# A change to a kernel

A Trainium2 kernel in raw Bass. Each change is traced through the code before it is run; then its result is given, and at the end why.

## The inputs

From the reference program:

~~~python
kernel_name = 'mk_prb_d2_jaxref_r8_25bf72'
~~~

The reference program's inputs, by name, type and shape:

~~~text
L0_attn_x: float32 [4, 256, 512]
L0_attn_Win: float32 [64, 512]
L0_attn_bin: float32 [64]
L0_attn_ln1_w: float32 [4, 64]
L0_attn_ln1_b: float32 [4, 64]
L0_attn_phz_re: float32 [4, 64]
L0_attn_phz_im: float32 [4, 64]
L0_attn_lc_re: float32 [4, 64]
L0_attn_lc_im: float32 [4, 64]
L0_attn_sc_lin: float32 [4, 64]
L0_attn_ln2_w: float32 [4, 64]
L0_attn_ln2_b: float32 [4, 64]
L0_attn_W1: float32 [4, 256, 64]
L0_attn_b1: float32 [4, 256]
L0_attn_W2: float32 [4, 64, 256]
L0_attn_b2: float32 [4, 64]
L0_attn_lnl_w: float32 [64]
L0_attn_lnl_b: float32 [64]
L0_attn_Wout: float32 [512, 64]
L0_attn_bout: float32 [512]
L0_ffn_gate_t: int32 [1792, 512]
L0_ffn_up_t: int32 [1792, 512]
L0_ffn_down_t: int32 [512, 1792]
L0_ffn_gate_s: float32 [1792]
L0_ffn_up_s: float32 [1792]
L0_ffn_down_s: float32 [512]
L1_attn_mask: int32 [512, 512]
L1_attn_weight: float32 [512, 512]
L1_attn_bias: float32 [512]
L1_ffn_U1: float32 [512, 128]
L1_ffn_V1: float32 [128, 2752]
L1_ffn_U2: float32 [1376, 128]
L1_ffn_V2: float32 [128, 512]
L1_ffn_b1: float32 [2752]
L1_ffn_b2: float32 [512]
~~~

## The kernel

This version passes the check below. Parts that the changes do not touch are left out, as marked.

~~~python
from contextlib import ExitStack
import concourse.bass as bass
from concourse import mybir
# ... lines 4 to 9 stand in the diff
AX = mybir.AxisListType
P = 128
NTOK, D = 1024, 512
NBLK = 2
BT = NTOK // NBLK
TPB = BT // P
KT = D // P
SEQ = 256
SPB = BT // SEQ
DEPTH, DIM, DFF = 4, 64, 256
FH = DFF // P
FF = 1792
FT = FF // P
# ... lines 23 to 28 stand in the diff
UNITS = 3
FIRST = 2
RING = 6
DPIECES = 4
# ... lines 33 to 37 left out
def columns(parts):
    at, n = {}, 0
    for name, width in parts:
        at[name] = n
        n += width
    return at, n
EARLY_AT, N_EARLY = columns(EARLY)
LATE_AT, N_LATE = columns(LATE)
# ... lines 46 to 49 left out
def dense_order():
# ... lines 51 to 60 left out
    hidden = [("hidden", 1, i) for i in range(IT)]
    dense += hidden[:2] + [("attn", 1, 0)] + hidden[2:]
    dense += [("attn", 1, 1), ("hidden_end", 1), ("attn", 1, 2), ("zcopy", 1), ("attn", 1, 3)]
    dense += [("out", 1, t) for t in range(TPB)]
    return dense
# ... lines 66 to 73 stand in the diff
            + [[("norm", layer, b, t)] for t in range(TPB)])
def build_order():
    dense = dense_order()
    after = [[] for _ in dense]
    def place(slots, jobs):
        assert len(slots) == len(jobs)
        for at, job in zip(slots, jobs):
            after[int(at)].append((at, job))
    place(LOAD_AT, [[("load", i)] for i in range(2, len(CODE_LOADS))])
    place(GROW_AT, [[("grow", i)] for i in range(EARLY_GROWTHS, GROWTHS)] + [[("seed", 3)], [("turn",)]])
# ... lines 84 to 92 stand in the diff
    place(U1_CAST_AT, [[("cast", "U1", 0)]])
    place(V1_AT, [[("cast", "V1", i)] for i in range(len(V1_CHUNKS))])
# ... lines 95 to 102 left out
    order = []
# ... lines 104 to 109 left out
    for step, rest in zip(dense, after):
        order.append(step)
        for _, job in sorted(rest, key=lambda r: r[0]):
            order += job
    return order
# ... lines 115 to 123 stand in the diff
ROOTN = 16
GROWTHS = SEQ.bit_length() - 1
LAG = 3
CODE_LOADS = (("gate", 2, 6), ("up", 2, 6), ("gate", 6, 14), ("up", 6, 14), ("down", 0, 7), ("down", 7, 14))
U1_AT = 85
LOAD_AT = (1.8, 1.9, 15.7, 12.9)
GROW_AT = (0, 0, 0, 0, 0.6, 0.8)
# ... lines 131 to 137 stand in the diff
XBIAS_AT = (22.6, 29.3)
MASK_AT = (33.1, 37.8, 39.5, 41.3, 42.4)
# ... lines 140 to 146 stand in the diff
YBIAS_AT = ((99.7, 103.0, 104.8, 108.7), (111.4, 116.1, 128.2, 128.7))
V2_AT = (88.4,)
def place_psum(order):
    where, turns, n = {}, [0] * (RING + 2), 0
    open_bank = None
    def take(key, bank=None):
        nonlocal n
        if bank is None:
            n += n % RING == open_bank
            bank = n % RING
            n += 1
        turns[bank] += 1
        where[key] = (bank, turns[bank])
    for f in range(FIRST):
        for kind in ("gate", "up"):
            take((kind, 0, f))
    for step in order:
        kind = step[0]
        if kind in ("gate", "up") and step[1] == 0 and step[2] < FIRST:
# ... lines 166 to 172 stand in the diff
            if step[3] == 0:
                take(key)
            open_bank = where[key][0] if step[3] < DPIECES - 1 else None
        elif kind == "w1":
            for half in range(FH):
                take((*step, half))
        elif kind == "hidden":
            take(("hgate", *step[1:]))
# ... lines 181 to 186 left out
def two_layers(nc: bass.Bass, x, gate, up, down, mask, weight, v1, u2, u1, v2, params, params2, wide64,
               rows, rows64, out):
    order = build_order()
# ... lines 190 to 195 left out
    with ExitStack() as ctx:
        def sb(name, shape, dt=F32, at=ctx):
            return at.enter_context(nc.sbuf_tensor(name, shape, dt))
        def sem(name):
            return ctx.enter_context(nc.semaphore(name))
        def overlay(first, second):
            size = lambda group: sum(w * (2 if dt == F16 else 4) for _, w, dt in group)
            small, large = sorted((first, second), key=size)
            with ExitStack() as s:
                tiles = {n: s.enter_context(nc.sbuf_tensor(n, [P, w], dt)) for n, w, dt in small}
            tiles |= {n: ctx.enter_context(nc.sbuf_tensor(n, [P, w], dt)) for n, w, dt in large}
            return tiles
        X = sb("X", [P, NTOK // P, D])
        XN = sb("XN", [P, TPB, D])
        stage = sb("stage", [P, NSTAGE, D], I32)
# ... lines 211 to 224 stand in the diff
                     [("yh1", KT * BT, F32R), ("yl1", KT * BT, F32R),
                      ("acth", UNITS * BT, F32R), ("actl", UNITS * BT, F32R)])
        r3 = overlay([("downw", FT * D, F16)],
                     [("V2h", D, F32R), ("V2l", D, F32R), ("zh", BT, F32R), ("zl", BT, F32R),
                      ("bias", 2 * D, F32)])
# ... lines 230 to 237 stand in the diff
                     [("Wh", KT * D, F32R), ("Wl", KT * D, F32R)])
        U1h, U1l = sb("U1h", [P, KT * RANK], F32R), sb("U1l", [P, KT * RANK], F32R)
        silu = sb("silu", [P, UNITS, BT])
        hid = sb("hid", [P, UNITS, BT])
        tmp = sb("tmp", [P, D])
# ... lines 243 to 246 left out
        sq = [sb(f"sq{b}", [P, TPB, DIM + 1]) for b in range(NBLK)]
        wsum = sb("wsum", [P, DEPTH * FH])
# ... lines 249 to 253 left out
        rad = sb("rad", [P, DEPTH])
        warm = sb("warm", [P, 1])
# ... lines 256 to 262 stand in the diff
        yl = [tile(r0, "yl0", KT), tile(r2, "yl1", KT)]
        codes = {"gate": tile(r1, "gatew", FT), "up": tile(r1, "upw", FT), "down": tile(r3, "downw", FT)}
# ... lines 265 to 274 stand in the diff
        turned = r4["turned"][:].rearrange("p (e l t) -> p e l t", e=2, l=DEPTH)
        prod = r4["prod"][:].rearrange("p (l a t c) -> p l a t c", l=DEPTH, a=2, c=2)
# ... lines 277 to 282 left out
        def col(name, i=0, n=1):
            tile, at = (early, EARLY_AT[name]) if name in EARLY_AT else (late, LATE_AT[name])
            return tile[:, at + i:at + i + n]
        ident, twocentre = col("ident", 0, P), col("twocentre", 0, DIM)
        winT = col("win", 0, KT * DIM).rearrange("p (k d) -> p k d", k=KT)
        w2T = col("w2", 0, DEPTH * FH * DIM).rearrange("p (l h d) -> p l h d", l=DEPTH, h=FH)
# ... lines 289 to 295 stand in the diff
        stage_in = [sem(f"stage_in{i}") for i in range(NSTAGE)]
        full = [sem(f"psum_full{i}") for i in range(RING + 2)]
        dve_chain, pool_chain = sem("dve_chain"), sem("pool_chain")
        xn_ready = sem("xn_ready")
        xt_hi, xt_lo = sem("xt_hi"), sem("xt_lo")
# ... lines 301 to 311 left out
        h_full = [sem(f"h_full{b}") for b in range(NBLK)]
        ln_ready = [sem(f"ln_ready{b}") for b in range(NBLK)]
        y_ready = [sem(f"y_ready{b}") for b in range(NBLK)]
        z_ready = [sem(f"z_ready{b}") for b in range(NBLK)]
        ff_ready = [sem(f"ff_ready{b}") for b in range(NBLK)]
# ... lines 317 to 323 stand in the diff
        wo_added = [sem(f"wo_added{b}") for b in range(NBLK)]
        act_used = sem("act_used")
# ... lines 326 to 332 stand in the diff
        def wait_full(eng, key):
            bank, turn = psum_at[key]
            eng.wait_ge(full[bank], turn)
        def released(key):
# ... lines 337 to 347 stand in the diff
                "up": lambda: (hid_ready, unit(b, rest[0]) + 1),
                "down": lambda: (down_read, at),
# ... lines 350 to 357 left out
        def wait_bank(pe, key):
            bank, turn = psum_at[key]
            if turn > 1:
                pe.wait_ge(*released(tenant[bank, turn - 1]))
        def bank_of(key):
            return banks[psum_at[key][0]]
# ... lines 364 to 386 left out
        ln_count = 2 * DEPTH + 1
# ... lines 388 to 397 left out
        def _(sp):
# ... lines 399 to 436 left out
            sp.dma_start(bias, rows[2:4].partition_broadcast(P)).then_inc(bias_in, 16)
            for t in range(NTOK // P):
                sp.wait_ge(out_ready, t + 1)
                c = slice(0, D // 2) if t == NTOK // P - 1 else slice(0, D)
                sp.dma_start(out[t][:, c], X[:, t, c]).then_inc(out_done, 16)
# ... lines 442 to 444 left out
        def _(pe):
            def transpose_tile(key, ready, count):
                wait_bank(pe, key)
                pe.wait_ge(ready, count)
                for k in range(KT):
                    mm = pe.transpose(bank_of(key)[:, k * P:(k + 1) * P],
                                      XN[:, key[2], k * P:(k + 1) * P], ident)
                mm.then_inc(full_of(key), 1)
# ... lines 453 to 456 left out
            def low_rank_down(b, i):
                n = unit1(b, i)
                pe.wait_ge(hid_lo, n + 1)
# ... lines 460 to 466 stand in the diff
                    pe.wait_ge(part_lo, general.index(("U2", i * RANK // D)) + 1)
                K, c = rows_of(i), slice(i * RANK, (i + 1) * RANK)
                mm = three_passes(banks[RING][:], [w[0:K, c] for w in split["U2"]],
# ... lines 470 to 477 stand in the diff
                for k in range(KT):
                    w = codes[kind][:, f, k * P:(k + 1) * P]
                    pe.matmul(bank_of(key)[:, c], w, xh[b][:, k, c], start=(k == 0), stop=False)
# ... lines 481 to 487 stand in the diff
            pe.wait_ge(prm_in, 16)
            for step in order:
                kind = step[0]
                if kind in ("xt", "yt"):
                    if step[0:2] == ("xt", 1):
                        transpose_tile(step, xn_act, step[2] + 1)
                    else:
                        layer = 0 if kind == "xt" else 1
# ... lines 496 to 526 stand in the diff
                    pe.wait_ge(low_ready[b], l + 1)
                    pe.wait_ge(part_lo, general.index(("W1", ((l + 1) * DFF - 1) // D)) + 1)
                    for half in range(FH):
# ... lines 530 to 533 left out
                        pe.matmul(bank_of(key)[:], W1l[:, c], xs[b], start=False,
                                  stop=True).then_inc(full_of(key), 1)
# ... lines 536 to 548 stand in the diff
                    wait_bank(pe, step)
                    pe.wait_ge(low_ready[b], DEPTH + 1)
# ... lines 551 to 555 left out
                elif kind == "first":
# ... lines 557 to 560 left out
                    pe.wait_ge(xt_lo, t + 1)
                    for kind in ("gate", "up"):
                        wait_codes(pe, kind, f)
                        mm = gate_up((kind, 0, f), slice(t * P, (t + 1) * P), f)
                        if t == TPB - 1:
                            mm.then_inc(full_of((kind, 0, f)), 1)
                elif kind in ("gate", "up") and (step[1] > 0 or step[2] >= FIRST):
# ... lines 568 to 570 left out
                    pe.wait_ge(xt_lo, TPB * (b + 1))
# ... lines 572 to 640 left out
        def _(act):
            def hidden_hi(n):
# ... lines 643 to 647 left out
                else:
                    b, i = divmod(n - NBLK * FT, IT)
                    K = rows_of(i)
                    if i >= UNITS:
                        act.wait_ge(act_used, b * (IT - 1) + i - UNITS + 1)
                    act.activation(acth[0:K, n % UNITS, :], hid[0:K, n % UNITS, :],
                                   ACT.Copy).then_inc(hid_hi, 1)
            act.dma_start(X[:, 0, D // 2:D], x[0][:, D // 2:D]).then_inc(x0_in, 16)
# ... lines 656 to 660 left out
            for step in order:
                kind = step[0]
                if kind == "norm" and step[1:3] == (0, 1):
                    t = step[3]
                    act.wait_ge(nmr_ready, 1)
                    wait_full(act, ("xt", 0, t))
                    act.activation(XN[:, t, :], X[:, TPB + t, :], ACT.Identity, bias=nmr[:, 1, t:t + 1],
                                   scale=root[NBLK][:, t:t + 1]).then_inc(xn_act, 1)
                elif kind == "xt":
                    _, b, t = step
                    wait_full(act, step)
# ... lines 672 to 684 stand in the diff
                    act.activation(codes[what][:, i, :], stage[:, slot(step[1:]), :],
                                   ACT.Copy).then_inc(codes_ready["act"], 1)
                elif kind == "decay":
                    act.wait_ge(size_ready, 1)
                    act.activation(rad[:], pz[:, 3, :], ACT.Tanh).then_inc(rad_ready, 1)
                elif kind == "yt":
                    _, b, t = step
                    wait_full(act, step)
                    src = bank_of(step)[:].rearrange("p (k n) -> p k n", k=KT)
                    act.activation(yh[b][:, :, t * P:(t + 1) * P], src, ACT.Copy).then_inc(yt_hi, 1)
                elif kind == "ln":
                    b = step[1]
                    squared[b] += 1
                    act.wait_ge(h_full[b], squared[b])
                    act.activation(sq[b][:, :, 0:DIM], h[b], ACT.Square, scale=DIM ** -0.5).then_inc(sq_ready[b], 1)
# ... lines 700 to 707 stand in the diff
                        (col("lnl_w"), col("lnl_b"))
# ... lines 709 to 723 stand in the diff
                    if n >= UNITS:
                        act.wait_ge(hid_ready, n - UNITS + 1)
                    wait_full(act, step)
                    act.activation(silu[:, n % UNITS, :], bank_of(step)[:], ACT.Silu,
                                   scale=col("gate_s", f)).then_inc(silu_ready, 1)
# ... lines 729 to 732 left out
                elif kind == "u1":
                    wait_full(act, step)
                    act.activation(ph, bank_of(step)[:], ACT.Copy).then_inc(p_hi, 1)
                elif kind == "hidden":
                    _, b, i = step
                    n = unit1(b, i)
                    K = rows_of(i)
                    act.wait_ge(hid_ready, n - UNITS + 1)
                    wait_full(act, ("hgate", b, i))
                    act.activation(silu[0:K, n % UNITS, :], bank_of(("hgate", b, i))[0:K, :], ACT.Silu,
                                   bias=col("fb_gate", i)[0:K, :]).then_inc(silu_ready, 1)
# ... lines 744 to 747 left out
                elif kind == "zcopy":
                    wait_full(act, ("zsum", step[1]))
                    act.activation(zh, banks[RING][:], ACT.Copy).then_inc(z_hi, 1)
            last = NTOK // P - 1
            act.wait_ge(out_ready, last + 1)
            act.dma_start(out[last][:, D // 2:D], X[:, last, D // 2:D]).then_inc(last_done, 16)
        @block.vector
        def _(dve):
            counts = {}
            def emit(ins, signal=dve_chain, hold=True):
                counts[id(signal)] = counts.get(id(signal), 0) + 1
                ins.then_inc(signal, 1)
                if hold:
# ... lines 761 to 770 stand in the diff
                kind = step[0]
                if kind == "stats":
                    _, layer, b, t = step
# ... lines 774 to 786 left out
                elif kind == "norm":
# ... lines 788 to 794 left out
                    if before >= 0:
                        wait_full(dve, ("yt" if before >= NBLK else "xt", before % NBLK, t))
                    emit(dve.tensor_scalar(XN[:, t, :], X[:, n, :], mv[:, t, 0:1], root[NBLK][:, t:t + 1],
                                           ALU.subtract, ALU.mult), xn_ready)
                elif kind == "xt":
# ... lines 800 to 802 left out
                    src = bank_of(step)[:].rearrange("p (k n) -> p k n", k=KT)
                    emit(dve.tensor_tensor(xl[b][:, :, c], src, xh[b][:, :, c], ALU.subtract), xt_lo)
                elif kind == "yt":
# ... lines 806 to 808 left out
                    src = bank_of(step)[:].rearrange("p (k n) -> p k n", k=KT)
# ... lines 810 to 815 left out
                elif kind == "rows":
                    n = (DEPTH + 1) * DIM
# ... lines 818 to 833 stand in the diff
                    mini_norms[b] += 1
                    if k == 0:
                        dve.wait_ge(eps_ready, NBLK)
                    dve.wait_ge(sq_ready[b], k + 1)
                    emit(dve.tensor_reduce(var[b][:], sq[b][:], AX.X, ALU.add), var_ready[b])
                elif kind == "scale":
# ... lines 840 to 845 left out
                    else:
                        src = h[b].unsqueeze(2).to_broadcast([P, TPB, 2, DIM])
                        dst = lno[b].rearrange("p t (c d) -> p t c d", c=2)
                        by = root[b][:].unsqueeze(2).unsqueeze(3).to_broadcast([P, TPB, 2, DIM])
                        emit(dve.tensor_tensor(dst, src, by, ALU.mult), ln_ready[b])
                elif kind == "low":
# ... lines 852 to 863 stand in the diff
                    elif b == 0:
                        dve.wait_ge(table_ready, l)
# ... lines 866 to 876 stand in the diff
                    c0, c1 = chunk_range(what, i)
                    src = stage[:, slot(step[1:]), 0:c1 - c0]
# ... lines 879 to 885 left out
                    else:
                        src = src.bitcast(F32)
                        if what == "V1":
                            wait_full(dve, ("up", 1, 2 * i + 1))
                        if what == "U2":
                            wait_full(dve, ("up", 1, FT - 1))
                        if what == "V2":
                            wait_full(dve, ("down", 1, TPB - 1))
# ... lines 894 to 911 left out
                elif kind == "down" and step[3] == DPIECES - 1:
                    _, b, t, _ = step
                    n = b * TPB + t
                    wait_full(dve, ("down", b, t))
                    if n == 0:
# ... lines 917 to 925 stand in the diff
                    wait_full(dve, step)
# ... lines 927 to 931 left out
                elif kind == "hidden":
                    _, b, i = step
                    n = unit1(b, i)
                    K = rows_of(i)
# ... lines 936 to 946 left out
                elif kind == "out":
# ... lines 948 to 950 left out
                    wait_full(dve, ("attn", b, t))
                    emit(dve.tensor_tensor(X[:, n, :], X[:, n, :], bank_of(("attn", b, t))[:],
                                           ALU.add), out_ready)
        @block.gpsimd
        def _(pool):
# ... lines 956 to 959 left out
                pool.wait_ge(pool_chain, done[0])
# ... lines 961 to 967 stand in the diff
            rooted = [0] * NBLK + [0]
# ... lines 969 to 973 left out
            for step in order:
                kind = step[0]
                if kind == "seed" and step[1] == 0:
                    re, im = col("re", 0, DEPTH), col("im", 0, DEPTH)
                    s2, whole, inv, size, zero, re1, im1, c1 = (pz[:, i, :] for i in range(8))
# ... lines 979 to 1060 left out
                elif kind == "hidden":
                    n = unit1(step[1], step[2])
                    K = rows_of(step[2])
# ... lines 1064 to 1073 left out
                elif kind == "cast" and step[1:] in general:
# ... lines 1075 to 1078 left out
                    pool.tensor_tensor(lo[:, c0:c1], stage[:, slot(step[1:]), 0:c1 - c0].bitcast(F32),
                                       hi[:, c0:c1].bitcast(F32), ALU.subtract).then_inc(part_lo, 1)
def kernel(**inputs):
# ... lines 1082 to 1085 left out
    A = {k[8:]: v for k, v in a.items() if k.startswith("L0_attn_")}
    tern = {k[7:]: v for k, v in a.items() if k.startswith("L0_ffn_")}
    low = {k[7:]: v for k, v in a.items() if k.startswith("L1_ffn_")}
# ... lines 1089 to 1096 left out
    eye = np.eye(DIM, dtype=np.float32)
# ... lines 1098 to 1104 stand in the diff
        "re": both(A["phz_re"]), "im": both(A["phz_im"]),
# ... lines 1106 to 1146 left out
~~~

## The check

Each version is built for the chip and then run in the instruction-level simulator with its race detector on. The run must end, and the outputs must be finite and agree with the reference within bounds. A version can fail by a data race, a semaphore race, a deadlock, NaN or inf, wrong values, a read of memory that it has not written, or a refusal by the build. The simulator fills memory that was never written with NaN and refuses most reads of bytes that still belong to an earlier tile.

## Change 1, to the kernel above

~~~diff
--- before.py
+++ after.py
@@ -4,6 +4,7 @@
 F32 = mybir.dt.float32
 F32R = mybir.dt.float32r
 F16 = mybir.dt.float16
+BF16 = mybir.dt.bfloat16
 I32 = mybir.dt.int32
 ALU = mybir.AluOpType
 ACT = mybir.ActivationFunctionType
@@ -23,6 +24,9 @@
 INTER, RANK = 1376, 128
 IT = -(-INTER // P)
 MB = 32
+QUAD = 32
+ROWPARTS = 3
+HSCALE = DIM
 EPS = 1e-5
 FIRST_LOADS = 4
 NSTAGE = 5
@@ -66,8 +70,9 @@
 def chain(b):
     jobs = [[("win", b), ("ln", b)], [("scale", b)]]
     for l in range(DEPTH):
-        jobs += [[("t1", b, l)], [("scan", b, l)], [("z", b, l), ("ln", b)], [("scale", b)], [("t3", b, l)],
-                 [("low", b)], [("w1", b, l)], [("w2", b, l), ("ln", b)], [("scale", b)]]
+        jobs += [[("t1", b, l)], [("scan", b, l)], [("zhigh", b, l)], [("zlow", b, l)], [("z", b, l), ("ln", b)],
+                 [("scale", b)], [("t3", b, l)], [("low", b)], [("w1", b, l)], [("wlow", b, l)],
+                 [("w2", b, l), ("ln", b)], [("scale", b)]]
     return jobs + [[("tf", b)], [("low", b)], [("wo", b, 0), ("wo", b, 1)], [("wo", b, 2), ("wo", b, 3)]]
 def norm_big(layer, b):
     return ([[("stats", layer, b, t)] for t in range(TPB)] + [[("root", layer, b, 0, TPB)]]
@@ -84,9 +89,9 @@
     place(LN_AT, norm_big(0, 1))
     place(TABLE_AT, [[("table", l)] for l in range(DEPTH)])
     place(XT_AT, [[("xt", 1, t)] for t in range(TPB)])
-    place(XCOPY_AT, [[("xcopy", 1, t)] for t in range(TPB)])
+    place(PREP_AT, [[("rowparts",)], [("winparts",)]])
     place(W1_AT, [[("cast", "W1", i)] for i in range(DEPTH * DFF // D)])
-    place(W2_AT, [[("centre", "w2")]])
+    place(W2_AT, [[("centre", "w2"), ("w2parts",)]])
     place(WOUT_AT, [[("cast", "Wout", 0)]])
     place(XBIAS_AT, [[("xbias", b)] for b in range(NBLK)])
     place(MASK_AT, [[("cast", "mask", k)] for k in range(KT)] + [[("maskones",)]])
@@ -115,9 +120,8 @@
 PROLOGUE = ((("stats", 0), ("stats", 1), ("load", 0), ("norm", 0), ("seed", 0), ("stats", 2), ("norm", 1), ("seed", 1)),
             (("xt", 0), ("codes", 0), ("norm", 2), ("seed", 2), ("stats", 3), ("grow", 0)),
             (("xt", 1), ("codes", 1), ("first", 0, 0), ("norm", 3), ("load", 1), ("grow", 1)),
-            (("xt", 2), ("rows", 0), ("first", 0, 1), ("xcopy", 0), ("first", 1, 0), ("grow", 2), ("grow", 3)),
-            (("xt", 3), ("centre", 0), ("first", 1, 1), ("xcopy", 1), ("first", 2, 0), ("first", 2, 1), ("xcopy", 2),
-             ("first", 3, 0), ("first", 3, 1), ("xcopy", 3)))
+            (("xt", 2), ("rows", 0), ("first", 0, 1), ("first", 1, 0), ("grow", 2), ("grow", 3)),
+            (("xt", 3), ("centre", 0), ("first", 1, 1), ("first", 2, 0), ("first", 2, 1), ("first", 3, 0), ("first", 3, 1)))
 EARLY_GROWTHS = 4
 WARM = 15
 FILL = 3
@@ -131,7 +135,7 @@
 LN_AT = (0, 0, 0, 0, 0.4, 2.2, 4.7, 6.7, 8.4)
 TABLE_AT = (5.1, 5.4, 6.1, 10.4)
 XT_AT = (4.3, 5.8, 8.0, 9.5)
-XCOPY_AT = (5.3, 7.4, 8.7, 10.0)
+PREP_AT = (0.1, 0.2)
 W1_AT = (5.8, 7.4)
 W2_AT = (8.6,)
 WOUT_AT = (32.2,)
@@ -140,7 +144,7 @@
 U1_CAST_AT = (45.3,)
 V1_AT = (48.1, 52.0, 56.9, 60.1, 65.6, 68.0)
 U2_AT = (73.0, 73.8, 75.3)
-CHAIN_AT = ((1.6, 5.3, 7.5, 7.5, 10.1, 11.4, 13.4, 14.2, 15.2, 17.4, 19.2, 21.4, 21.5, 26.1, 27.3, 28.9, 30.2, 32.6, 34.6, 35.5, 37.2, 37.9, 41.6, 44.4, 45.5, 45.8, 47.7, 50.0, 51.2, 53.7, 55.4, 58.2, 59.1, 61.0, 62.4, 63.7, 66.1, 69.6, 72.0, 73.1, 74.6, 75.5), (12.3, 14.4, 15.7, 16.3, 18.1, 19.6, 23.3, 24.5, 26.1, 27.3, 29.3, 31.3, 32.4, 35.0, 37.3, 38.6, 38.7, 41.5, 42.0, 44.7, 46.0, 46.0, 50.3, 52.9, 53.6, 54.6, 55.1, 58.3, 60.2, 61.3, 64.2, 66.7, 68.6, 69.5, 72.8, 74.4, 75.3, 76.1, 78.2, 78.7, 82.0, 82.5))
+CHAIN_AT = ((1.6, 5.3, 7.5, 7.5, 8.8, 9.3, 10.1, 11.4, 13.4, 14.2, 15.2, 16.5, 17.4, 19.2, 21.4, 21.5, 23.8, 24.7, 26.1, 27.3, 28.9, 30.2, 32.6, 33.8, 34.6, 35.5, 37.2, 37.9, 39.8, 40.5, 41.6, 44.4, 45.5, 45.8, 47.7, 49.1, 50.0, 51.2, 53.7, 55.4, 56.8, 57.4, 58.2, 59.1, 61.0, 62.4, 63.7, 65.1, 66.1, 69.6, 72.0, 73.1, 74.6, 75.5), (12.3, 14.4, 15.7, 16.3, 17.2, 17.6, 18.1, 19.6, 23.3, 24.5, 26.1, 26.8, 27.3, 29.3, 31.3, 32.4, 33.7, 34.2, 35.0, 37.3, 38.6, 38.7, 41.5, 41.8, 42.0, 44.7, 46.0, 46.0, 48.1, 49.0, 50.3, 52.9, 53.6, 54.6, 55.1, 57.0, 58.3, 60.2, 61.3, 64.2, 65.5, 66.0, 66.7, 68.6, 69.5, 72.8, 74.4, 74.9, 75.3, 76.1, 78.2, 78.7, 82.0, 82.5))
 WMASK_AT = (67.6, 69.3, 75.7, 75.9)
 W_AT = (82.3, 83.1, 85.4, 87.1)
 LN1_AT = ((76.0, 76.1, 76.1, 76.9, 76.9, 78.0, 78.4, 78.4, 78.4, 80.2, 81.0, 81.3, 82.1), (82.0, 86.3, 87.4, 90.0, 90.1, 91.6, 92.9, 93.4, 94.6, 95.5, 96.4, 97.7, 98.8))
@@ -166,7 +170,9 @@
             continue
         if kind == "xt" and step[1] == 0 and step[2] >= 2:
             take(step, RING + step[2] - 2)
-        elif kind in ("xt", "yt", "t1", "t3", "tf", "wo", "maskones", "gate", "up", "u1"):
+        elif kind == "t1":
+            take(step, RING + 1)
+        elif kind in ("xt", "yt", "t3", "tf", "wo", "maskones", "gate", "up", "u1"):
             take(step)
         elif kind == "down":
             key = ("down", *step[1:3])
@@ -211,14 +217,15 @@
         early, late = sb("early", [P, N_EARLY]), sb("late", [P, N_LATE])
         W1h, W1l = sb("W1h", [P, DEPTH * DFF], F32R), sb("W1l", [P, DEPTH * DFF], F32R)
         Wouth, Woutl = sb("Wouth", [P, D], F32R), sb("Woutl", [P, D], F32R)
-        onesr = sb("onesr", [P, P], F32R)
+        ones = sb("ones", [P, P], BF16)
         bc = sb("bc", [P, 2, D])
-        rowhl = sb("rowhl", [P, DEPTH + 1, DIM], F32R)
-        r0 = overlay([("XT", KT * BT, F32), ("xh0", KT * BT, F16), ("xl0", KT * BT, F16)],
+        rowp = sb("rowp", [P, DEPTH + 1, DIM], BF16)
+        centre16 = sb("centre16", [P, DIM], F16)
+        r0 = overlay([("xh0", KT * BT, F16), ("xl0", KT * BT, F16), ("winp", 2 * KT * DIM, F16),
+                      ("w2p", 2 * DEPTH * FH * DIM, F16)],
                      [("yh0", KT * BT, F32R), ("yl0", KT * BT, F32R)])
         r5 = overlay([("xh1", KT * BT, F16), ("xl1", KT * BT, F16)], [("U2h", IT * RANK, F32R)])
-        r6 = overlay([(f"uscan{b}", BT, F32) for b in range(NBLK)],
-                     [(f"xs{b}", BT, F32R) for b in range(NBLK)])
+        xs = [sb(f"xs{b}", [P, BT], F32R)[:] for b in range(NBLK)]
         r1 = overlay([("gatew", FT * D, F16), ("upw", FT * D, F16)],
                      [("V1h", FT * D // 2, F32R), ("V1l", FT * D // 2, F32R)])
         r2 = overlay([("hidh", FT * BT, F16), ("hidl", FT * BT, F16)],
@@ -230,8 +237,8 @@
         U2l = sb("U2l", [P, IT * RANK], F32R)
         mini = []
         for b in range(NBLK):
-            mini += [(f"lno{b}", TPB * P, F32), (f"ymini{b}", BT, F32),
-                     (f"yff{b}", FH * BT, F32)]
+            mini += [(f"lno{b}", TPB * P, F32), (f"sh{b}", BT, F16), (f"sl{b}", BT, F16),
+                     (f"yffh{b}", FH * BT, F16), (f"yffl{b}", FH * BT, F16)]
         r4 = overlay(mini + [("rot", DEPTH * SEQ, F32), ("rot_t", 2 * SEQ, F32),
                              ("fine", DEPTH * 2 * (ROOTN + 1), F32), ("coarse", DEPTH * 2 * (ROOTN + 1), F32),
                              ("turned", 2 * DEPTH * ROOTN, F32), ("prod", DEPTH * 2 * ROOTN, F32)],
@@ -256,7 +263,8 @@
         msum = sb("msum", [P, KT * D // MB])
         m01 = sb("m01", [P, KT * D // MB])
         tile = lambda group, name, a: group[name][:].rearrange("p (a n) -> p a n", a=a)
-        XT = tile(r0, "XT", KT)
+        winp = r0["winp"][:].rearrange("p (i k d) -> p i k d", i=2, k=KT)
+        w2p = r0["w2p"][:].rearrange("p (i l h d) -> p i l h d", i=2, l=DEPTH, h=FH)
         xh = [tile(r0, "xh0", KT), tile(r5, "xh1", KT)]
         xl = [tile(r0, "xl0", KT), tile(r5, "xl1", KT)]
         yh = [tile(r0, "yh0", KT), tile(r2, "yh1", KT)]
@@ -265,10 +273,8 @@
         hidh, hidl = tile(r2, "hidh", FT), tile(r2, "hidl", FT)
         acth, actl = tile(r2, "acth", UNITS), tile(r2, "actl", UNITS)
         lno = [tile(r4, f"lno{b}", TPB) for b in range(NBLK)]
-        ymini = [r4[f"ymini{b}"][:] for b in range(NBLK)]
-        uscan = [r6[f"uscan{b}"][:] for b in range(NBLK)]
-        xs = [r6[f"xs{b}"][:] for b in range(NBLK)]
-        yff = [tile(r4, f"yff{b}", FH) for b in range(NBLK)]
+        sh, sl = ([r4[f"{n}{b}"][:] for b in range(NBLK)] for n in ("sh", "sl"))
+        yffh, yffl = ([tile(r4, f"{n}{b}", FH) for b in range(NBLK)] for n in ("yffh", "yffl"))
         rot = r4["rot"][:].rearrange("p (l t) -> p l t", l=DEPTH)
         rot_t = r4["rot_t"][:].rearrange("p (a t) -> p a t", a=2)
         fine, coarse = (r4[n][:].rearrange("p (l t c) -> p l t c", l=DEPTH, c=2) for n in ("fine", "coarse"))
@@ -289,7 +295,8 @@
         DOWN_S, BOUT = range(2)
         bias = tile(r3, "bias", 2)
         banks = [ctx.enter_context(nc.psum_tensor(f"bank{i}", [P, D], F32)) for i in range(RING + 2)]
-        h = [banks[RING + b][:, 0:TPB * DIM].rearrange("p (t d) -> p t d", t=TPB) for b in range(NBLK)]
+        hrow = [banks[RING][:, b * TPB * DIM:(b + 1) * TPB * DIM] for b in range(NBLK)]
+        h = [hrow[b].rearrange("p (t d) -> p t d", t=TPB) for b in range(NBLK)]
         x_in = [sem(f"x_in{t}") for t in range(NTOK // P)]
         prm_in, late_in, bc_in, row64_in = sem("prm_in"), sem("late_in"), sem("bc_in"), sem("row64_in")
         bias_in = sem("bias_in")
@@ -317,7 +324,10 @@
         eps_ready = sem("eps_ready")
         size_ready, rad_ready = sem("size_ready"), sem("rad_ready")
         tables_ready, table_ready = sem("tables_ready"), sem("table_ready")
-        xt_copied = sem("xt_copied")
+        centre_ready = sem("centre_ready")
+        scan_done = [sem(f"scan_done{b}") for b in range(NBLK)]
+        scan_hi = [sem(f"scan_hi{b}") for b in range(NBLK)]
+        ff_exact = [sem(f"ff_exact{b}") for b in range(NBLK)]
         p_hi, p_lo, z_hi, z_lo = sem("p_hi"), sem("p_lo"), sem("z_hi"), sem("z_lo")
         out_ready, out_done, last_done, x0_in = sem("out_ready"), sem("out_done"), sem("last_done"), sem("x0_in")
         down_read = sem("down_read")
@@ -326,7 +336,7 @@
         low_ready = [sem(f"low_ready{b}") for b in range(NBLK)]
         xn_act, nmr_ready, neg_ready = sem("xn_act"), sem("nmr_ready"), sem("neg_ready")
         row_ready, ones_ready = sem("row_ready"), sem("ones_ready")
-        win_centred, w2_centred = sem("win_centred"), sem("w2_centred")
+        win_parted, w2_parted = sem("win_parted"), sem("w2_parted")
         sq_ready = [sem(f"sq_ready{b}") for b in range(NBLK)]
         var_ready = [sem(f"var_ready{i}") for i in range(NBLK + 1)]
         root_ready = [sem(f"root_ready{i}") for i in range(NBLK + 1)]
@@ -337,11 +347,11 @@
             kind, b, *rest = key if len(key) > 1 else (*key, 0)
             at = b * TPB + (rest[0] if rest else 0) + 1
             return {
-                "xt": lambda: (xt_copied, at),
+                "xt": lambda: (xt_lo, at),
                 "yt": lambda: (yt_lo, at),
-                "t1": lambda: (y_ready[b], 2 * rest[0] + 1),
-                "t3": lambda: (y_ready[b], 2 * rest[0] + 2),
-                "tf": lambda: (y_ready[b], 2 * DEPTH + 1),
+                "t1": lambda: (z_ready[b], rest[0] + 1),
+                "t3": lambda: (low_ready[b], rest[0] + 1),
+                "tf": lambda: (low_ready[b], DEPTH + 1),
                 "w1": lambda: (ff_ready[b], FH * rest[0] + rest[1] + 1),
                 "wo": lambda: (wo_added[b], rest[0] + 1),
                 "gate": lambda: (silu_ready, unit(b, rest[0]) + 1),
@@ -460,7 +470,8 @@
                 if i == 0:
                     if b == 0:
                         pe.wait_ge(part_lo, general.index(("U2", 0)) + 1)
-                        pe.wait_ge(ln_ready[0], ln_count)
+                        for at in range(NBLK):
+                            pe.wait_ge(ln_ready[at], ln_count)
                     else:
                         pe.wait_ge(z_lo, 1)
                 if b == 0 and i * RANK // D > 0:
@@ -470,8 +481,8 @@
                                   [a[0:K, n % UNITS, :] for a in (acth, actl)], i == 0, i == IT - 1)
                 return mm.then_inc(full[RING] if i == IT - 1 else act_used, 1)
             def add_row(b, i, first):
-                pe.matmul(banks[RING + b][:, 0:TPB * DIM], onesr[:],
-                          rowhl[:, i:i + 1, :].to_broadcast([P, TPB, DIM]),
+                n = ROWPARTS * QUAD
+                pe.matmul(hrow[b], ones[0:n, :], rowp[0:n, i:i + 1, :].to_broadcast([n, TPB, DIM]),
                           start=first, stop=False, skip_group_check=True)
             def gate_up(key, c, f):
                 kind, b = key[0:2]
@@ -481,7 +492,7 @@
                     mm = pe.matmul(bank_of(key)[:, c], w, xl[b][:, k, c], start=False, stop=(k == KT - 1))
                 return mm
             def constants():
-                pe.matmul(banks[0][:], onesr[:], onesr[:, 0:1].to_broadcast([P, D]), start=True, stop=True)
+                pe.matmul(banks[0][:], ones[:], ones[:, 0:1].to_broadcast([P, D]), start=True, stop=True)
             pe.wait_ge(ones_ready, 1)
             for _ in range(WARM):
                 constants()
@@ -496,31 +507,34 @@
                         transpose_tile(step, xn_ready, (layer + step[1]) * TPB + step[2] + 1)
                 elif kind == "win":
                     b = step[1]
-                    pe.wait_ge(xt_copied, TPB * (b + 1))
-                    pe.wait_ge(win_centred, 1)
+                    pe.wait_ge(xt_lo, TPB * (b + 1))
+                    pe.wait_ge(win_parted, 1)
                     pe.wait_ge(row_ready, 1)
                     add_row(b, DEPTH, True)
                     for t in range(TPB):
                         for k in range(KT):
-                            mm = pe.matmul(h[b][:, t, :], XT[:, k, t * P:(t + 1) * P], winT[:, k, :],
-                                           start=False, stop=False, skip_group_check=True)
+                            for tokens, w in ((xh, 0), (xl, 0), (xh, 1)):
+                                mm = pe.matmul(h[b][:, t, :], tokens[b][:, k, t * P:(t + 1) * P],
+                                               winp[:, w, k, :], start=False, stop=False,
+                                               skip_group_check=True)
                     mm.then_inc(h_full[b], 1)
                 elif kind in ("t1", "t3", "tf"):
                     b = step[1]
                     count = DEPTH * 2 + 1 if kind == "tf" else 2 * step[2] + (1 if kind == "t1" else 2)
                     wait_bank(pe, step)
                     pe.wait_ge(ln_ready[b], count)
-                    rows_out = P if kind == "t1" else DIM
+                    n = P if kind == "t1" else DIM
                     for t in range(TPB):
-                        mm = pe.transpose(bank_of(step)[0:rows_out, t * P:(t + 1) * P],
-                                          lno[b][:, t, 0:rows_out], ident)
+                        mm = pe.transpose(bank_of(step)[0:n, t * P:(t + 1) * P], lno[b][:, t, 0:n], ident)
                     mm.then_inc(full_of(step), 1)
                 elif kind == "z":
                     _, b, l = step
                     pe.wait_ge(z_ready[b], l + 1)
+                    pe.wait_ge(centre_ready, 1)
                     for t in range(TPB):
-                        mm = pe.matmul(h[b][:, t, :], ymini[b][:, t * P:(t + 1) * P], twocentre,
-                                       start=False, stop=False, skip_group_check=True)
+                        for part in (sh, sl):
+                            mm = pe.matmul(h[b][:, t, :], part[b][:, t * P:(t + 1) * P], centre16[:],
+                                           start=False, stop=False, skip_group_check=True)
                     mm.then_inc(h_full[b], 1)
                 elif kind == "w1":
                     _, b, l = step
@@ -536,13 +550,14 @@
                 elif kind == "w2":
                     _, b, l = step
                     pe.wait_ge(ff_ready[b], FH * (l + 1))
-                    pe.wait_ge(w2_centred, 1)
+                    pe.wait_ge(w2_parted, 1)
                     add_row(b, l, False)
                     for t in range(TPB):
                         for half in range(FH):
-                            mm = pe.matmul(h[b][:, t, :], yff[b][:, half, t * P:(t + 1) * P],
-                                           w2T[:, l, half, :], start=False, stop=False,
-                                           skip_group_check=True)
+                            for part, w in ((yffh, 0), (yffl, 0), (yffh, 1)):
+                                mm = pe.matmul(h[b][:, t, :], part[b][:, half, t * P:(t + 1) * P],
+                                               w2p[:, w, l, half, :], start=False, stop=False,
+                                               skip_group_check=True)
                     mm.then_inc(h_full[b], 1)
                 elif kind == "wo":
                     _, b, t = step
@@ -672,13 +687,9 @@
                     src = bank_of(step)[:].rearrange("p (k n) -> p k n", k=KT)
                     c = slice(t * P, (t + 1) * P)
                     act.activation(xh[b][:, :, c], src, ACT.Copy).then_inc(xt_hi, 1)
-                elif kind == "xcopy":
-                    _, b, t = step
-                    if b == 1 and t == 0:
-                        act.wait_ge(h_full[0], 1)
-                    act.wait_ge(xt_lo, b * TPB + t + 1)
-                    src = bank_of(("xt", b, t))[:].rearrange("p (k n) -> p k n", k=KT)
-                    act.activation(XT[:, :, t * P:(t + 1) * P], src, ACT.Copy).then_inc(xt_copied, 1)
+                elif kind == "winparts":
+                    act.wait_ge(late_in, 16)
+                    act.activation(centre16[:], twocentre, ACT.Copy).then_inc(centre_ready, 1)
                 elif kind == "cast" and step[1:] in ternary["act"]:
                     _, what, i = step
                     landed(act, step[1:])
@@ -700,8 +711,12 @@
                 elif kind == "t1":
                     _, b, l = step
                     wait_full(act, step)
-                    act.activation(ymini[b], bank_of(step)[:], ACT.Silu, bias=col("ln1_b", l),
+                    act.activation(bank_of(step)[:], bank_of(step)[:], ACT.Silu, bias=col("ln1_b", l),
                                    scale=col("ln1_w", l)).then_inc(y_ready[b], 1)
+                elif kind == "zhigh":
+                    _, b, l = step
+                    act.wait_ge(scan_done[b], l + 1)
+                    act.activation(sh[b], bank_of(("t1", b, l))[:], ACT.Copy).then_inc(scan_hi[b], 1)
                 elif kind in ("t3", "tf"):
                     b = step[1]
                     w, c = (col("ln2_w", step[2]), col("ln2_b", step[2])) if kind == "t3" else \
@@ -709,15 +724,17 @@
                     wait_full(act, step)
                     half = bank_of(step)[0:DIM, :]
                     act.activation(xs[b][0:DIM, :], half, ACT.Identity, bias=c[0:DIM, :], scale=w[0:DIM, :])
-                    act.activation(ymini[b][DIM:P, :], half, ACT.Identity,
+                    act.activation(half, half, ACT.Identity,
                                    bias=c[0:DIM, :], scale=w[0:DIM, :]).then_inc(y_ready[b], 1)
                 elif kind == "w1":
                     _, b, l = step
                     for half in range(FH):
                         key = (*step, half)
                         wait_full(act, key)
-                        act.activation(yff[b][:, half, :], bank_of(key)[:], ACT.Silu,
-                                       bias=col("b1", l * FH + half)).then_inc(ff_ready[b], 1)
+                        bias_ = col("b1", l * FH + half)
+                        act.activation(yffh[b][:, half, :], bank_of(key)[:], ACT.Silu, bias=bias_)
+                        act.activation(bank_of(key)[:], bank_of(key)[:], ACT.Silu,
+                                       bias=bias_).then_inc(ff_exact[b], 1)
                 elif kind == "gate":
                     _, b, f = step
                     n = unit(b, f)
@@ -761,10 +778,10 @@
                     dve.wait_ge(signal, counts[id(signal)])
             def less_mean(rows, total, signal=dve_chain):
                 emit(dve.tensor_reduce(total, rows, AX.X, ALU.add))
-                emit(dve.scalar_tensor_tensor(out=rows, in0=total.unsqueeze(2).to_broadcast(list(rows.shape)),
-                                              scalar=-1.0 / DIM, in1=rows, op0=ALU.mult, op1=ALU.add),
-                     signal)
-            emit(dve.memset(onesr[:].bitcast(F32), 1.0 / DIM), ones_ready)
+                emit(dve.scalar_tensor_tensor(out=rows, in0=rows, scalar=float(HSCALE),
+                                              in1=total.unsqueeze(2).to_broadcast(list(rows.shape)),
+                                              op0=ALU.mult, op1=ALU.subtract), signal)
+            emit(dve.memset(ones[:], 1.0 / QUAD), ones_ready)
             mini_norms = [0] * NBLK
             lows = [0] * NBLK
             for step in order:
@@ -818,16 +835,29 @@
                     raw = tmp[:, 0:n].rearrange("p (l d) -> p l d", d=DIM)
                     dve.wait_ge(row64_in, 16)
                     less_mean(raw, wsum[0:P, 0:DEPTH + 1])
-                    emit(dve.tensor_copy(rowhl[:], raw))
-                    emit(dve.tensor_tensor(rowhl[DIM:P, :, :], raw[DIM:P, :, :],
-                                           rowhl[DIM:P, :, :].bitcast(F32), ALU.subtract), row_ready)
+                elif kind == "rowparts":
+                    raw = tmp[:, 0:(DEPTH + 1) * DIM].rearrange("p (l d) -> p l d", d=DIM)
+                    parts = [slice(i * QUAD, (i + 1) * QUAD) for i in range(ROWPARTS)]
+                    whole = slice(0, ROWPARTS * QUAD)
+                    emit(dve.tensor_copy(rowp[whole], raw[whole]))
+                    emit(dve.tensor_tensor(raw[whole], raw[whole], rowp[whole], ALU.subtract))
+                    emit(dve.tensor_copy(rowp[parts[1]], raw[parts[1]]), hold=False)
+                    emit(dve.tensor_copy(rowp[parts[2]], raw[parts[2]]))
+                    emit(dve.tensor_tensor(raw[parts[2]], raw[parts[2]], rowp[parts[2]], ALU.subtract))
+                    emit(dve.tensor_copy(rowp[parts[2]], raw[parts[2]]), row_ready)
+                elif kind == "winparts":
+                    emit(dve.tensor_copy(winp[:, 0], winT))
+                    emit(dve.tensor_tensor(winp[:, 1], winT, winp[:, 0], ALU.subtract), win_parted)
+                elif kind == "w2parts":
+                    emit(dve.tensor_copy(w2p[:, 0], w2T))
+                    emit(dve.tensor_tensor(w2p[:, 1], w2T, w2p[:, 0], ALU.subtract), w2_parted)
                 elif kind == "centre":
                     if step[1] == "win":
                         dve.wait_ge(late_in, 16)
-                        less_mean(winT, wsum[:, 0:KT], win_centred)
+                        less_mean(winT, wsum[:, 0:KT])
                     else:
                         less_mean(late[:, LATE_AT["w2"]:LATE_AT["w2"] + DEPTH * FH * DIM].rearrange(
-                            "p (a d) -> p a d", d=DIM), wsum[:], w2_centred)
+                            "p (a d) -> p a d", d=DIM), wsum[:])
                 elif kind == "ln":
                     b = step[1]
                     k = mini_norms[b]
@@ -852,12 +882,22 @@
                     b = step[1]
                     lows[b] += 1
                     dve.wait_ge(y_ready[b], 2 * lows[b] if lows[b] <= DEPTH else 2 * DEPTH + 1)
-                    emit(dve.tensor_tensor(xs[b][DIM:P, :], ymini[b][DIM:P, :],
-                                           xs[b][0:DIM, :].bitcast(F32), ALU.subtract), low_ready[b])
+                    exact = bank_of(("t3", b, lows[b] - 1) if lows[b] <= DEPTH else ("tf", b))[0:DIM, :]
+                    emit(dve.tensor_tensor(xs[b][DIM:P, :], exact, xs[b][0:DIM, :].bitcast(F32),
+                                           ALU.subtract), low_ready[b])
+                elif kind == "zlow":
+                    _, b, l = step
+                    dve.wait_ge(scan_hi[b], l + 1)
+                    emit(dve.tensor_tensor(sl[b], bank_of(("t1", b, l))[:], sh[b], ALU.subtract), z_ready[b])
+                elif kind == "wlow":
+                    _, b, l = step
+                    for half in range(FH):
+                        dve.wait_ge(ff_exact[b], FH * l + half + 1)
+                        emit(dve.tensor_tensor(yffl[b][:, half, :], bank_of(("w1", b, l, half))[:],
+                                               yffh[b][:, half, :], ALU.subtract), ff_ready[b])
                 elif kind == "scan":
                     _, b, l = step
-                    y = ymini[b].rearrange("p (s t) -> p s t", s=SPB)
-                    u = uscan[b].rearrange("p (s t) -> p s t", s=SPB)
+                    y = bank_of(("t1", b, l))[:].rearrange("p (s t) -> p s t", s=SPB)
                     turn = rot[:, l, :].unsqueeze(1).to_broadcast([P, SPB, SEQ])
                     if l == 0:
                         dve.wait_ge(rad_ready, 1)
@@ -866,11 +906,11 @@
                     dve.wait_ge(y_ready[b], 2 * l + 1)
                     emit(dve.tensor_tensor(y, y, turn, ALU.mult))
                     for s in range(SPB):
-                        emit(dve.tensor_tensor_scan(u[:, s, :], rad[:, l:l + 1].to_broadcast([P, SEQ]),
+                        emit(dve.tensor_tensor_scan(y[:, s, :], rad[:, l:l + 1].to_broadcast([P, SEQ]),
                                                     y[:, s, :], scan0[:, l:l + 1], ALU.mult, ALU.add),
                              hold=s == SPB - 1)
-                    emit(dve.scalar_tensor_tensor(out=y, in0=u, scalar=col("scl", l), in1=turn,
-                                                  op0=ALU.mult, op1=ALU.mult), z_ready[b])
+                    emit(dve.scalar_tensor_tensor(out=y, in0=y, scalar=col("scl", l), in1=turn,
+                                                  op0=ALU.mult, op1=ALU.mult), scan_done[b])
                 elif kind == "cast" and step[1:] not in ternary["act"]:
                     _, what, i = step
                     landed(dve, step[1:])
@@ -917,9 +957,9 @@
                         dve.wait_ge(bc_in, 16)
                     if t == 0:
                         dve.wait_ge(x_biased, TPB * (b + 1))
-                    emit(dve.tensor_tensor(tmp[:], bank_of(("down", b, t))[:], bc[:, DOWN_S, :],
-                                           ALU.mult), down_read)
-                    emit(dve.tensor_tensor(X[:, n, :], X[:, n, :], tmp[:], ALU.add))
+                    whole = bank_of(("down", b, t))[:]
+                    emit(dve.tensor_tensor(whole, whole, bc[:, DOWN_S, :], ALU.mult))
+                    emit(dve.tensor_tensor(X[:, n, :], X[:, n, :], whole, ALU.add), down_read)
                 elif kind == "wo":
                     _, b, t = step
                     n = b * TPB + t
@@ -961,7 +1001,7 @@
             link(pool.memset(powers[:, 0, :], -0.5))
             link(pool.memset(powers[:, 1, :], 0.5))
             for b in range(NBLK):
-                pool.memset(sq[b][:, :, DIM:DIM + 1], EPS).then_inc(eps_ready, 1)
+                pool.memset(sq[b][:, :, DIM:DIM + 1], EPS * HSCALE ** 2).then_inc(eps_ready, 1)
             for start in (fine, coarse):
                 link(pool.memset(start[:, :, 0, 0:1], 1.0))
                 link(pool.memset(start[:, :, 0, 1:2], 0.0))
@@ -1098,7 +1138,7 @@
     parts = {
         "ident": np.eye(P, dtype=np.float32),
         "blockones": np.kron(np.eye(P // MB), np.ones((MB, MB))).astype(np.float32),
-        "twocentre": np.concatenate([eye, eye]) - np.float32(1 / DIM),
+        "twocentre": HSCALE * np.concatenate([eye, eye]) - np.float32(HSCALE / DIM),
         "sign": np.repeat(np.array([[1.0], [-1.0]], np.float32), DIM, axis=0),
         "gate_s": tiles(tern["gate_s"], FT), "up_s": tiles(tern["up_s"], FT),
         "ln1_w": both(A["ln1_w"]), "ln1_b": both(A["ln1_b"]),
~~~

### Trace

1. Hunks in order.
   - Adds BF16, `QUAD=32`, `ROWPARTS=3`, `HSCALE=64`.
   - `chain` gains zhigh, zlow and wlow jobs. `place` drops xcopy and adds rowparts, winparts and w2parts. `CHAIN_AT` grows to match.
   - `take` pins `t1` to bank RING+1 = 7.
   - SBUF: `onesr` becomes bf16 `ones`; adds `rowp`, `centre16`, `winp`, `w2p`, `sh/sl`, `yffh/yffl`; drops `XT`, `uscan`, `ymini`, `rowhl`.
   - `h[0]` and `h[1]` move into one bank: `banks[RING][:, b*256:(b+1)*256]`.
   - Semaphores: `scan_done`, `scan_hi`, `ff_exact`, `centre_ready`, `win_parted`, `w2_parted`; `released` is re-targeted.
   - PE: `low_rank_down` waits on both blocks; win, z and w2 use fp16 pieces.
   - ACT: t1, t3 and w1 write PSUM in place. DVE: zlow, wlow, a scan in PSUM, and `down` in place. Host: `twocentre` is scaled.

2. Chain lengths. One layer is t1, scan, zhigh, zlow, z, scale, t3, low, w1, wlow, w2, scale: 12 jobs. Two before, 48, and four after make 54. The b=1 list puts t1(1,0) at 15.7, zlow at 17.6, z at 18.1; w2(1,3) is index 48, slot 75.3. The b=0 list puts win at 1.6, z(0,0) at 10.1, w2(0,0) at 17.4 and t1(0,1) at 21.4. These order as intended.

3. Can the t1 tenants of bank 7 deadlock? The first tenant is xt(0,3), released by `xt_lo` 4. Then t1(0,0) is released by `z_ready[0]` 1, from zlow at 9.3. t1(1,0) at 15.7 is released by zlow at 17.6, before t1(0,1) at 21.4. Each release precedes the next take in `order`; no cycle appears there.

4. Are the new in-place PSUM writes legal? ACT writes `bank_of(step)` as fp32 and DVE writes fp32 `y`, 4-byte writes that the Trainium skill's PSUM page allows. zlow takes one PSUM input and one SBUF input (`sh`). The scan has `y` in PSUM as its tensor input and `rad` in SBUF. The last `down` sum has X in SBUF and `whole` in PSUM. No instruction takes two PSUM tensors. These are legal.

5. Who writes the pieces before the first read? zhigh waits `scan_done[b] >= l+1` and fills `sh`, incrementing `scan_hi`; zlow waits on that and fills `sl`, incrementing `z_ready`; PE waits `z_ready >= l+1`. For w2, the two ACT writes precede `ff_exact`, DVE waits FH*l+half+1 and PE waits `ff_ready >= 2(l+1)`. `centre16` follows `late_in` and precedes `centre_ready`. The names all have writers.

6. Is the row arithmetic right? `less_mean` now gives 64*row − total = 64*(row − mean). rowp quadrant 0 holds the bf16 head, quadrant 1 the next piece, quadrant 2 the third. `ones` is 1/32 over 96 partitions; with each quadrant's 32 rows alike, every piece sums to itself. `EPS * HSCALE ** 2` and `twocentre` carry the same factor 64. The scale is consistent.

7. Is w2p overwritten by yl0? In r0 the pieces follow xh0 and xl0 (8 KiB): winp at 8–9 KiB, w2p at 9–11 KiB, within yl0 at 8–16 KiB. Layer-1 LN for b=0 starts at slot 76.0, after the PE issues w2(1,3) at 75.3; DVE's scale(1) at 76.1 follows that w2 through its chain. The exact yt slots are left out; nothing printed shows an overlap.

8. What happens to the written-bits of bank 6, which now holds both residuals? `hrow[0]` is columns 0–255 and `hrow[1]` columns 256–511 of the same 2 KiB. The win branch keeps `add_row(b, DEPTH, True)` for each b, and `add_row` passes `start=first`. The output spans 128 partitions, four quadrants. The Trainium skill's PSUM page says a first matmul clears the bits of the whole bank over the quadrants written, leaving data, and that a later matmul without it overwrites where the bit is clear.

9. First trip: win(0) at 1.6 clears bank 6 and sets columns 0–255; its token matmuls add. z(0,0) at 10.1 adds to columns 0–255, correctly. Then win(1) at 12.3 issues `start=True` on columns 256–511 and clears the bits of columns 0–255 also. The data of h[0] stays, so reads before the next PE write see good values.

10. Next trip: w2(0,0) at 17.4 begins with `add_row(0, 0, False)` onto columns 0–255. All bits there are clear, so the row bias overwrites the residual and sets the bits; the yff products then add onto the bias alone. The win projection and z(0,0) of tokens 0–511 are gone. Could a printed line restore them? No copy of h exists, and `skip_group_check=True` only bears on the group check. Before the change b=1 had bank RING+1, so its start touched nothing of b=0. Later layers, z(0,1) at 26.1 onward, add to the truncated residual. Every value stays finite, since EPS holds the root.

11. A second effect of the shared bank: ACT squares and DVE scales h[0] while PE may write h[1]. For example, scale(0) sits at 19.2 and z(1,0) at 18.1, which waits only `z_ready[1]` and `centre_ready`. Columns are disjoint, but the PSUM page counts any two engines on one bank and quadrant as a collision. No printed wait joins the two chains, so a bank conflict is possible, depending on timing and on whether the detector works by bank or by bytes.

12. Weighing: the lost residual follows from PE issue order alone (win(1) between z(0,0) and w2(0,0)), on every schedule, and reaches the block-0 attention output added into X. The bank overlap is the weaker, schedule-dependent fault. The forecast is finite but wrong outputs, with a bank race as the rival.

Verdict before the run: it gives wrong values (chance of passing: 5 in 100).

### Result

The version failed with a data race.

~~~text
PsumBankConflict: PSUM bank conflict (core 0): PE WRITE(bank6) and the earlier Activation READ(bank6) both use PSUM bank 6, partitions 0-31, and nothing orders them: the earlier instruction is Activation instruction #36 and engine PE is only synchronized with Activation instructions through #33.
Prior Instruction I-2418 : ACT Activation wait:S[h_full0]>=2 out=[dt.float32@sq0_set:[[260, 128], [65, 4], [1, 64]]] in=[dt.float32@bank6_set:[[512, 128], [1, 256]], 0, 0.125, 0] func=ActivationFunctionType.Square  update:S[sq_ready0]++1
Current Instruction I-519 :  PE Matmult wait:S[row_ready]>=1 out=[dt.float32@bank6_set+256:[[512, 128], [1, 256]]] in=[dt.bfloat16@rowp_set+256:[[320, 96], [0, 4], [1, 64]], dt.bfloat16@ones_set:[[128, 96], [1, 128]]] start_tensor_calc=True stop_tensor_calc=False tile_size=(128, 128) tile_position=(0, 0) 
~~~

## Trying a fix

Step 11 found it: PE instruction I-519, the `add_row` of `win` for block 1 on `bank6_set+256`, is unordered against ACT's Square of block 0. Each use of bank 6 needs waits for the other block's earlier uses. Steps 8 to 10's second `start` needs mending too.

~~~diff
--- before.py
+++ after.py
@@ -341,4 +341,19 @@
         var_ready = [sem(f"var_ready{i}") for i in range(NBLK + 1)]
         root_ready = [sem(f"root_ready{i}") for i in range(NBLK + 1)]
+        res_user = {"win": "pe", "z": "pe", "w2": "pe", "ln": "act", "scale": "dve"}
+        res_signal = {"pe": h_full, "act": sq_ready, "dve": ln_ready}
+        res_count = {(who, b): 0 for who in res_signal for b in range(NBLK)}
+        res_waits = {who: [] for who in res_signal}
+        for res_step in order:
+            if res_step[0] in res_user:
+                me, other = res_user[res_step[0]], 1 - res_step[1]
+                res_waits[me].append([(signal[other], res_count[who, other])
+                                      for who, signal in res_signal.items()
+                                      if who != me and res_count[who, other] > 0])
+                res_count[me, res_step[1]] += 1
+        res_turns = {who: iter(waits) for who, waits in res_waits.items()}
+        def residual_turn(eng, who):
+            for signal, count in next(res_turns[who]):
+                eng.wait_ge(signal, count)
         def wait_full(eng, key):
             bank, turn = psum_at[key]
@@ -511,5 +526,6 @@
                     pe.wait_ge(win_parted, 1)
                     pe.wait_ge(row_ready, 1)
-                    add_row(b, DEPTH, True)
+                    residual_turn(pe, "pe")
+                    add_row(b, DEPTH, b == 0)
                     for t in range(TPB):
                         for k in range(KT):
@@ -532,4 +548,5 @@
                     pe.wait_ge(z_ready[b], l + 1)
                     pe.wait_ge(centre_ready, 1)
+                    residual_turn(pe, "pe")
                     for t in range(TPB):
                         for part in (sh, sl):
@@ -552,4 +569,5 @@
                     pe.wait_ge(ff_ready[b], FH * (l + 1))
                     pe.wait_ge(w2_parted, 1)
+                    residual_turn(pe, "pe")
                     add_row(b, l, False)
                     for t in range(TPB):
@@ -708,4 +726,5 @@
                     squared[b] += 1
                     act.wait_ge(h_full[b], squared[b])
+                    residual_turn(act, "act")
                     act.activation(sq[b][:, :, 0:DIM], h[b], ACT.Square, scale=DIM ** -0.5).then_inc(sq_ready[b], 1)
                 elif kind == "t1":
@@ -868,4 +887,5 @@
                     emit(dve.tensor_reduce(var[b][:], sq[b][:], AX.X, ALU.add), var_ready[b])
                 elif kind == "scale":
+                    residual_turn(dve, "dve")
                     b = step[1]
                     k = mini_norms[b] - 1
~~~

Every PE, ACT and DVE use of the residual bank now waits for the other block's earlier uses in `order`, and only block 0 clears the written-bits, so block 1 overwrites clear columns. The new waits point to earlier steps only, which argues against deadlock. The risks are the left-out start of the `scale` branch, likely counting `ln_ready` once per step, and a further fault in the new split arithmetic. A pass is more likely than not. Chance of passing: 72 in 100.

The patched version passed the check.

The run confirms that the patched version passes; it was not run on a chip. The waits cure the fault and leave `t1` in bank 7 and both residuals in one bank. They give up overlap between the blocks at bank 6, ACT and DVE reads included. `b == 0` was not tested alone. The helper needs one `ln_ready` increment per `scale`: those lines are left out, though `ln_count` matches the nine steps.

## Why change 1 failed

The deciding rule is that of the simulator's message: two engines in one PSUM bank on the same partitions must be ordered, at any columns. The Trainium skill's PSUM page agrees. Before the change `banks[RING + b]` kept the blocks apart.

A chip would be harmed: an overlap in time raises `PSUM_COLLISION`, and by the same page block 1's start clears block 0's written-bits, so the residual is overwritten (not run).

The trace in hindsight. Step 11 found the right kind of fault but picked a pair that is ordered, and step 12 then ranked it second. The assumption was "No printed wait joins the two chains." The single DVE queue joins them at the quoted place: the `ln` reduce of block 0 at 17.4 waits on `sq_ready[0]` before `zlow` of block 1 at 17.6 signals `z_ready[1]`. DVE's block 1 reduce at 18.1, which follows `z`, also stands before the scale at 19.2.

Step 9 had the guilty instruction, win(1) at 12.3, and said reads before the next PE write "see good values". It did not ask which reads of bank 6 were still open. `win` waits on `xt_lo`, `win_parted` and `row_ready`, and none of them covers the Square at 10.1; the wait on `ln_ready[0]` in `t3` comes only at 13.4.

That missing order is fixed by the issue order and semaphores, not by chance, and the version failed on it before any values were reported. The second fault, the lost residual of steps 8 to 10, follows from the PSUM page but was not run by itself; the patched version mends it with `b == 0`.

To carry over. When a change puts two independently scheduled accumulators into one PSUM bank, take each pair of accesses to it from two different engines on the same 32-partition quadrant, reads and writes alike and at any column, and check that the later one is ordered after the earlier. A start matmul there also clears the other accumulator's written-bits in the quadrants that it writes.
